# A change to a kernel

A Trainium2 kernel in raw Bass. Each change is traced through the code before it is run; then its result is given, and at the end why.

## The inputs

From the reference program:

~~~python
kernel_name = 'mk_hybrid_d1_jaxref_r4_a3fcd7'
~~~

The reference program's inputs, by name, type and shape:

~~~text
L0_attn_a_hidden_states: float32 [8, 512, 256]
L0_attn_a_Wq: float32 [256, 256]
L0_attn_a_bq: float32 [256]
L0_attn_a_Wk: float32 [256, 256]
L0_attn_a_bk: float32 [256]
L0_attn_a_Wv: float32 [256, 256]
L0_attn_a_bv: float32 [256]
L0_attn_a_Wo: float32 [256, 256]
L0_attn_a_bo: float32 [256]
L0_attn_b_conv_w: float32 [256, 1, 4]
L0_attn_b_conv_b: float32 [256]
L0_attn_b_x_proj_dt_w: float32 [64, 256]
L0_attn_b_dt_proj_w: float32 [256, 64]
L0_attn_b_dt_proj_b: float32 [256]
L0_attn_b_B_proj_w: float32 [16, 256]
L0_attn_b_C_proj_w: float32 [16, 256]
L0_attn_b_A_log: float32 [256, 16]
L0_attn_b_D_param: float32 [256]
L0_ffn_router_w: float32 [256, 8]
L0_ffn_w1: float32 [8, 256, 512]
L0_ffn_w3: float32 [8, 256, 512]
L0_ffn_w2: float32 [8, 512, 256]
~~~

## The kernel

This version passes the check below. Parts that the changes do not touch are left out, as marked.

~~~python
from contextlib import ExitStack
from dataclasses import dataclass
import concourse.bass as bass
from concourse import mybir
F32 = mybir.dt.float32
BF16 = mybir.dt.bfloat16
I32 = mybir.dt.int32
ALU = mybir.AluOpType
ACT = mybir.ActivationFunctionType
AX = mybir.AxisListType
P = 128
B, S, H = 8, 512, 256
NH, HD = 16, 16
T = B * S
NT = T // P
QT = S // P
HC = H // P
E, F = 8, 512
# ... lines 19 to 24 left out
ROUTED = 2 * T
CAP = T + P
MTILES = ROUTED // P + E - 1
MTILES += MTILES % 2
SPARE = MTILES - ROUTED // P
ROWS = E * CAP + SPARE * P
# ... lines 31 to 36 stand in the diff
AHEAD_OF_TWO = 20
PAUSE = 6
LOADED_FIRST = 5
INSIDE = LATE + AHEAD_OF_TWO
XR = 4
# ... lines 42 to 45 left out
HX = H + 1 + E
# ... lines 47 to 53 left out
CF_IOTA = 3 * P
CF_FRESH = CF_IOTA + QT * E
# ... lines 56 to 58 left out
CF_N = CF_TB + MTILES * E
# ... lines 60 to 63 left out
def build_attention(nc, sems, x, cf, cb, d, eps, way, rest, x_rest, x_kept, kept):
# ... lines 65 to 71 left out
    with ExitStack() as ctx:
        def sb(name, shape, dt=F32):
            return ctx.enter_context(nc.sbuf_tensor(name, shape, dt))
        def ps(name, shape):
            return ctx.enter_context(nc.psum_tensor(name, shape, F32))
        used = []
        def sem(name):
            used.append(sems.enter_context(nc.semaphore(name)))
            return used[-1]
# ... lines 81 to 89 left out
        xh = sb("at_xh", [P, QT, H])
        xT = sb("at_xT", [P, HC, S])
# ... lines 92 to 103 left out
        attnT = sb("attnT", [P, HC, S])
# ... lines 105 to 107 left out
        O = ps("O", [P, 512])
        misc = [ps(f"misc{i}", [P, 512]) for i in range(2)]
        w_in = sem("w_in")
# ... lines 111 to 145 left out
        aT_evac = sem("aT_evac")
        wo_psum = sem("wo_psum")
# ... lines 148 to 154 stand in the diff
                project(b, b)
                values(b, b)
# ... lines 157 to 174 left out
        def _(sp):
# ... lines 176 to 219 left out
            def keep(b):
# ... lines 221 to 223 left out
                sp.dma_start(x_kept[:, bass.ds(QT * b, QT), :], x[:, bass.ds(QT * b, QT), :]).then_inc(kept, 16)
            def attend(b, par, nxt, more):
# ... lines 226 to 229 left out
                if more:
                    store_parts(b + 2, par)
# ... lines 232 to 238 stand in the diff
            def norm(b):
                pass
# ... lines 241 to 255 left out
            for i in range(2):
                for c in range(HC):
                    nc.gpsimd.tensor_copy(wqkvo[:, i, c, :].rearrange("p (m e g) -> p m e g", m=HC, e=HD),
# ... lines 259 to 265 stand in the diff
                act.wait_ge(var_ready, b + 1)
# ... lines 267 to 269 left out
            def turned(b):
                for c in range(HC):
                    act.wait_ge(xT_psum, HC * b + c + 1)
                    nc.scalar.copy(xT[:, c, :], misc[1 - c][:, :]).then_inc(xT_ready, 1)
# ... lines 274 to 343 left out
        def _(dve):
# ... lines 345 to 408 left out
            def attend(b, par, nxt, more):
                for h in range(NH):
# ... lines 411 to 419 left out
                    if not isinstance(b, int) or b >= 1:
# ... lines 421 to 427 left out
                            way.choose(dve, b - 1)
# ... lines 429 to 435 stand in the diff
                    pair = misc[1 - n][:, :].rearrange("p (i e) -> p i e", i=2)
                    nc.vector.tensor_tensor(xb, xb, pair, ALU.add).then_inc(wo_evac, 1)
                    dve.wait_ge(wo_evac, 2 * b + n + 1)
                    nc.vector.tensor_tensor(
                        xb, xb, obias[:, :].rearrange("p (a e) -> p a e", a=1).to_broadcast([P, 2, H]),
                        ALU.add).then_inc(wo_sum, 1)
# ... lines 442 to 448 left out
            dve.wait_ge(w_in, 16 * NW)
# ... lines 450 to 454 left out
            way.choose(dve, B - 1)
# ... lines 456 to 463 stand in the diff
                pe.wait_ge(xh_ready, b + 1)
                if isinstance(b, int) and b < 2:
# ... lines 466 to 525 left out
            def scores(b, par, h, ahead):
                for n, kts in enumerate(((0,), (1,), (2, 3))):
# ... lines 528 to 531 left out
                    at = 0
# ... lines 533 to 564 left out
            def attend(b, par, nxt, more):
                pe.wait_ge(m_stacked, 16 * SPLITS * (b + 1))
                for h in range(NH):
# ... lines 568 to 597 left out
                        turn_heads(b, h // 4 - 1, more)
                    if nxt and h == MAXIMA_SLOT:
# ... lines 600 to 605 stand in the diff
                for c in range(HC):
                    for i in range(QT):
                        last = nc.tensor.transpose(misc[1 - c][:, i * P:(i + 1) * P], attn[:, i, c * P:(c + 1) * P], ident)
# ... lines 609 to 619 left out
            pe.wait_ge(w_in, 16 * NW)
            pe.wait_ge(by_dim, 2 * HC)
            pe.wait_ge(ones_set, 6)
            pe.wait_ge(way.router_in, 16)
            schedule(pe, norm, project, values, maxima, attend)
            pe.wait_ge(wo_evac, 2 * B)
# ... lines 626 to 632 stand in the diff
    act.wait_ge(step, 2 * count + 1)
    for i in range(QT):
        last = nc.scalar.activation(shift[:, i:i + 1], mv[:, i, 0:1], ACT.Identity, scale=minus[:, i:i + 1])
    last.then_inc(step, 1)
    act.wait_ge(step, 2 * count + 2)
# ... lines 638 to 641 left out
class Router:
    CHOOSE, PLACE, WEIGH = 12, 9, 5
    def __init__(self, nc, keep_sems, keep, tag, cf, eps, zero, xs, scattered, first=None):
        def sb(name, shape, dt=F32):
            return keep.enter_context(nc.sbuf_tensor(f"{tag}_{name}", shape, dt))
        self.tag, self.zero, self.scattered = tag, zero, scattered
        self.router = sb("router", [P, HC, E])
        self.tile_expert = sb("tile_expert", [P, MTILES], I32)
        self.tile_row = sb("tile_row", [P, MTILES], I32)
        self.free = sb("free", [P, E])
        tables = {"tile_expert_f": [P, MTILES], "tcmp": [P, MTILES, E], "tsum": [P, MTILES],
                  "padded": [P, E], "ends": [P, E], "delta": [P, E], "padf": [P, E]}
        self.tables = first.tables if first else {name: sb(name, shape) for name, shape in tables.items()}
        self.tile_expert_f, self.tcmp, self.tsum = (self.tables[name] for name in ("tile_expert_f", "tcmp", "tsum"))
# ... lines 656 to 664 stand in the diff
        self.ones = cf[:, CF_ONE:CF_ONE + P]
        self.iota = cf[:, CF_IOTA:CF_IOTA + QT * E].rearrange("p (t e) -> p t e", e=E)
        self.fresh = cf[:, CF_FRESH:CF_FRESH + QT * E]
        self.region = cf[:, CF_REGION:CF_REGION + E]
        self.part = cf[:, CF_PART:CF_PART + 1]
# ... lines 670 to 676 stand in the diff
        def sem(name):
            self.used.append(sems.enter_context(nc.semaphore(f"{self.tag}_{name}")))
            return self.used[-1]
# ... lines 680 to 688 stand in the diff
        self.rstd = sb("rstd", [P, QT])
# ... lines 690 to 702 stand in the diff
        self.pick = sb("pick", [P, QT])
        self.both = sb("both", [P, QT, E])
        self.total = sb("total", [P, E, QT])
# ... lines 706 to 719 stand in the diff
        self.rstd_ready = sem("rstd_ready")
        self.xh_ready = sem("xh_ready")
# ... lines 722 to 724 left out
        self.by_expert = sem("by_expert")
# ... lines 726 to 732 left out
        self.gap_ready = sem("gap_ready")
        self.ratio_ready = sem("ratio_ready")
# ... lines 735 to 743 stand in the diff
        dve.wait_ge(self.step_end, 1)
        for i in range(2):
            for t in range(QT):
                nc.vector.tensor_scalar(self.xh[i][:, t, ROW_ID:ROW_ID + 1], self.part, float((QT * (i - 2) + t) * P), None,
                                        ALU.add).then_inc(self.row_ready, 1)
# ... lines 749 to 773 left out
        def then(ins):
            nonlocal k
            self._then(dve, ins, r, k)
            k += 1
# ... lines 778 to 793 left out
    def place(self, dve, r, par):
        nc = self.nc
        k = self.CHOOSE
        def then(ins):
            nonlocal k
            self._then(dve, ins, r, k)
            k += 1
        flat = "p e t -> p (e t)"
        dve.wait_ge(self.counted, r + 1)
        then(nc.vector.tensor_copy(self.total[:, :, :], self.count_bank[:, 256:256 + QT * E].rearrange("p (t e) -> p e t", e=E)))
        then(nc.vector.tensor_tensor_scan(self.run[:, :, :].rearrange(flat), self.fresh, self.total[:, :, :].rearrange(flat), 0.0,
# ... lines 805 to 812 stand in the diff
                                      self.run[:, :, :].rearrange("p e t -> p t e"), ALU.add)
        ins.then_inc(self.placed, 1)
# ... lines 815 to 819 left out
        nc.vector.tensor_copy(self.slot_now[par][:, :, :], self.slotf[:, :, :]).then_inc(self.slot_ready, 1)
    def weigh(self, dve, r, par):
        nc = self.nc
        k = self.CHOOSE + self.PLACE
        def then(ins):
            nonlocal k
            self._then(dve, ins, r, k)
            k += 1
# ... lines 828 to 838 left out
        nc.vector.tensor_scalar(row_id, row_id, float(2 * QT * P), None, ALU.add).then_inc(self.row_ready, 1)
        nc.vector.tensor_tensor(row_w, row_w, self.tmp[:, :, :], ALU.add).then_inc(self.row_ready, 1)
    def _then_end(self, dve, ins):
# ... lines 842 to 852 stand in the diff
            self._then_end(dve, ins)
        def over_levels(a):
            return a.rearrange("p (l e) -> p l e", l=1).to_broadcast([P, NL, E])
# ... lines 856 to 873 stand in the diff
        then(nc.vector.tensor_tensor(starts[:, :, :], ends[:, :, :], count[:, :, :], ALU.subtract))
        then(nc.vector.tensor_tensor(off[:, :, :], before, starts[:, :, :], ALU.subtract))
        then(nc.vector.scalar_tensor_tensor(out=off[:, :, :], in0=over_levels(self.region), scalar=1.0 / P, in1=off[:, :, :],
# ... lines 877 to 880 left out
        then(nc.vector.tensor_copy(self.found["none"][:, :], own[:, NL - 1, E - 1:E]))
        then(nc.vector.tensor_tensor(own[:, :, :], open_[:, :, :], own[:, :, :], ALU.subtract))
        then(nc.vector.tensor_tensor(off[:, :, :], off[:, :, :], own[:, :, :], ALU.mult))
        then(nc.vector.tensor_reduce(self.found["off"][:, :], flat(off[:, :, :]), AX.X, ALU.add))
        then(nc.vector.tensor_tensor(own[:, :, :], own[:, :, :], over_levels(self.iota[:, 0, :]), ALU.mult))
        then(nc.vector.tensor_reduce(self.found["expert"][:, :], flat(own[:, :, :]), AX.X, ALU.add))
        then(nc.vector.tensor_tensor(self.found["expert"][:, :], self.found["expert"][:, :], self.found["none"][:, :], ALU.subtract))
        then(nc.vector.tensor_scalar(self.found["shift"][:, :], ends[:, NL - 1, E - 1:E], -1.0, float(E * CAP // P), ALU.mult, ALU.add))
        then(nc.vector.tensor_tensor(self.found["shift"][:, :], self.found["shift"][:, :], self.found["none"][:, :], ALU.mult))
        then(nc.vector.tensor_tensor(self.found["row"][:, :], self.found["off"][:, :], self.part, ALU.add))
        then(nc.vector.tensor_tensor(self.found["row"][:, :], self.found["row"][:, :], self.found["shift"][:, :], ALU.add))
        nc.vector.tensor_scalar(self.wide[:, 0, :], self.ident[:, 0:MTILES], self.found["expert"][:, 0:1], None,
# ... lines 893 to 915 stand in the diff
        self.nc.tensor.matmul(bank[:, 288:288 + 2 * MTILES], self.ones,
                              self.wide.rearrange("p k t -> p (k t)"), start=True, stop=True).then_inc(self.tables_wide, 1)
# ... lines 918 to 935 left out
    def turn(self, pe, r, par, cs=range(HC)):
# ... lines 937 to 964 left out
    def count(self, pe, r):
# ... lines 966 to 969 left out
    def _tick(self, n):
        return self.nc.gpsimd.tensor_tensor(self.tick[:, n:n + 1], self.part, self.part, ALU.mult)
    def start_pool(self, pool):
        for i in range(2):
            self._tick(1).then_inc(self.xh_free, 1)
            pool.wait_ge(self.xh_free, i + 1)
    def scatter(self, pool, r, par):
        pool.wait_ge(self.slot_ready, r + 1)
        pool.wait_ge(self.row_ready, 2 * QT + 2 * (r + 1))
        self._tick(0)
        for c in range(2):
            for i in range(QT):
                pool.indirect_dma_start(out=self.xs, out_offset=bass.IndirectOffsetOnAxis(ap=self.slot_now[par][:, c, i:i + 1], axis=0),
                                        in_=self.xh[par][:, i, :], in_offset=None).then_inc(self.scattered, 16)
# ... lines 984 to 996 stand in the diff
        def sb(name, shape, dt=F32):
            return ctx.enter_context(nc.sbuf_tensor(f"{tag}_{name}", shape, dt))
        def ps(name, shape):
            return ctx.enter_context(nc.psum_tensor(f"{tag}_{name}", shape, F32))
        def sem(name):
            return sems.enter_context(nc.semaphore(f"{tag}_{name}"))
# ... lines 1003 to 1006 left out
        tick = sb("ex_tick", [P, 1])
        part = cf[:, CF_PART:CF_PART + 1]
        xT = [sb(f"exT{i}", [P, HC, P]) for i in range(2)]
# ... lines 1010 to 1013 left out
        xT_p = ps("xT_p", [P, 512])
# ... lines 1015 to 1017 left out
        out_p = [ps(f"out_p{i}", [P, 512]) for i in range(2)]
# ... lines 1019 to 1032 left out
        def rows_of(eng, m, t):
            row = eng.value_load(tile_row[0:1, bass.ds(t, 1)], min_val=0, max_val=ROWS - P)
# ... lines 1035 to 1037 left out
        def _(sp):
            for e in range(E):
                if e:
# ... lines 1041 to 1046 stand in the diff
                sp.sem_clear(used)
        @block.gpsimd
        def _(pool):
            def add_rows(t, n):
# ... lines 1051 to 1053 left out
                nc.gpsimd.tensor_tensor(tick[:, :], part, part, ALU.mult).then_inc(ticked, 1)
                pool.indirect_dma_start(out=total, out_offset=bass.IndirectOffsetOnAxis(ap=row_id[:, n:n + 1], axis=0),
                                        in_=yo[:, n, :], in_offset=None, bounds_check=T - 1, oob_is_err=False,
                                        compute_op=ALU.add).then_inc(stored[n], 16)
            def settled(round_, n):
                pool.wait_ge(stored[n], 16 * (round_ + 1))
            for n in range(LB):
                pool.dma_start(xin[:, n, :], rows_of(pool, xs, n)).then_inc(loaded[n], 16)
            def turn_over(t, n, round_, before):
                pool.wait_ge(x_turned, t + 1)
                pool.wait_ge(row_read, t + 1)
                pool.dma_start(xin[:, n, :], rows_of(pool, xs, t + LB)).then_inc(loaded[n], 16)
# ... lines 1066 to 1073 stand in the diff
            for n in range(LB):
                settled(n_tiles // LB - 1 if n else n_tiles // LB - 2, (n - 1) % LB)
                add_rows(n_tiles - LB + n, n)
            settled(n_tiles // LB - 1, LB - 1)
        @block.scalar
        def _(act):
            nc.scalar.preload_act_table(ACT.Silu)
            def copy_x(t, par):
                act.wait_ge(x_turned, t + 1)
                nc.scalar.copy(xT[par][:, :, :], xT_p[:, 0:HC * P].rearrange("p (c t) -> p c t", c=HC)).then_inc(xT_ready, 1)
# ... lines 1084 to 1097 left out
        def _(dve):
            def known(t, n, round_):
# ... lines 1100 to 1102 left out
                nc.vector.tensor_tensor(row_w[:, n, :], xin[:, n, ROW_W:ROW_W + E], e, ALU.mult).then_inc(row_read, 1)
                dve.wait_ge(row_read, t + 1)
                nc.vector.tensor_reduce(row_share[:, n:n + 1], row_w[:, n, :], AX.X, ALU.add).then_inc(row_known, 1)
            def put_out(it, t, par, n):
                dve.wait_ge(out_done, t + 1)
                dve.wait_ge(row_known, t + 1)
                nc.vector.tensor_scalar(yo[:, n, :], out_p[par][:, 0:H], row_share[:, n:n + 1], None, ALU.mult).then_inc(y_ready, 1)
            def gated(t, par):
# ... lines 1111 to 1117 stand in the diff
                put_out(0, n - 1, (n - 1) % 2, n - 1)
            def round_(it):
                for n in range(LB):
                    gated(LB * it + n, n % 2)
                    m = (n - 1) % LB
                    if n:
                        dve.wait_ge(stored[m], 16 * it)
                        known(LB * it + n - 1, m, it)
                    else:
                        if not isinstance(it, int):
                            dve.wait_ge(stored[m], 16 * (it - 1))
# ... lines 1129 to 1137 left out
        def _(pe):
# ... lines 1139 to 1165 left out
                    last = nc.tensor.transpose(hT_p[:, c, :], hid[par][:, c * P:(c + 1) * P], ident)
                last.then_inc(h_turned, 1)
            def down(t, par):
                e = nc.tensor.value_load(tile_expert[0:1, bass.ds(t, 1)], min_val=0, max_val=E - 1)
                pe.wait_ge(hT_ready, t + 1)
                if not isinstance(t, int) or t >= 2:
                    pe.wait_ge(y_ready, t - 1)
                for c in range(FC):
                    last = nc.tensor.matmul(out_p[par][:, 0:H], hT[par][:, c, :], w2[:, e, c, :], start=c == 0, stop=c == FC - 1)
                last.then_inc(out_done, 1)
# ... lines 1176 to 1181 stand in the diff
                    turn_h(t, n % 2)
                    gate_up(t + 1, (n + 1) % 2)
                    turn_x(t + 2, n % 2, (n + 2) % LB, it + (n + 2) // LB)
# ... lines 1185 to 1203 left out
class MambaWeights:
    def __init__(self, nc, sems, ctx, d, cb_in):
        def sb(name, shape, dt=F32):
            return ctx.enter_context(nc.sbuf_tensor(f"ma_{name}", shape, dt))
# ... lines 1208 to 1216 left out
        self.w_in = sems.enter_context(nc.semaphore("ma_w_in"))
        self.d, self.cb_in = d, cb_in
    def load(self, sp):
        d, w_in = self.d, self.w_in
# ... lines 1221 to 1230 left out
def build_mamba(nc, sems, cf, weights, eps, x_kept, back, way2, x_out, kept, ffn1, ffn2):
# ... lines 1232 to 1234 left out
    with ExitStack() as ctx:
        def sb(name, shape, dt=F32):
            return ctx.enter_context(nc.sbuf_tensor(f"ma_{name}", shape, dt))
        def ps(name, shape):
            return ctx.enter_context(nc.psum_tensor(f"ma_{name}", shape, F32))
        def sem(name):
            return sems.enter_context(nc.semaphore(f"ma_{name}"))
        convw, convb, wdt, wdt2, dtb = weights.convw, weights.convb, weights.wdt, weights.wdt2, weights.dtb
        wbc, spread, A, D, w_in = weights.wbc, weights.spread, weights.A, weights.D, weights.w_in
# ... lines 1244 to 1250 left out
        shift = sb("shift", [P, QT])
        xh = sb("xh", [P, QT, H])
# ... lines 1253 to 1272 left out
        pp = ps("pp", [P, 512])
        tile_g = ps("tile_g", [P, 512])
        tile_u = ps("tile_u", [P, 512])
# ... lines 1276 to 1293 left out
        t_known = sem("t_known")
# ... lines 1295 to 1302 left out
        t_out = sem("t_out")
# ... lines 1304 to 1307 left out
        def at(b):
# ... lines 1309 to 1345 left out
        y_ready = sem("y_ready")
# ... lines 1347 to 1353 stand in the diff
            states(-1, 1, True, True)
# ... lines 1355 to 1379 left out
        def _(sp):
# ... lines 1381 to 1401 left out
            def load_rows(i):
# ... lines 1403 to 1405 left out
                row = sp.value_load(source(i).tile_row[0:1, number(i):number(i) + 1], min_val=0, max_val=ROWS - P)
# ... lines 1407 to 1428 left out
            sp.wait_ge(way2.tables_ready, 1)
            sp.wait_ge(way2.scattered, 16 * 2 * QT * (FULL_AT[0] + 1))
            load_first(LATE)
            for i in range(LATE, LATE + NX - 1):
# ... lines 1433 to 1439 stand in the diff
            def soft(b, par):
                pool.wait_ge(log_z, b + 1)
                if not isinstance(b, int) or b >= 2:
# ... lines 1443 to 1448 left out
                nc.gpsimd.tensor_tensor(mag[:, :, :], mag[:, :, :], ez[:, :, :], ALU.add).then_inc(soft_step, 1)
                pool.wait_ge(soft_step, 3 * b + 3)
                nc.gpsimd.tensor_tensor(dt[par][:, :, :], mag[:, :, :], pos[:, :, :], ALU.add).then_inc(dt_ready, 1)
# ... lines 1452 to 1511 left out
            schedule(pool, {}, prepare, start, states)
# ... lines 1513 to 1519 stand in the diff
            act.wait_ge(w_in, 16 * NW)
            nc.scalar.activation(A[:, :, :], A[:, :, :], ACT.Exp).then_inc(a_exp, 1)
            def inv_std(b, par):
# ... lines 1523 to 1529 left out
                normalize_on_act(nc, act, xh, x, at(b), mv, rstd, minus, shift, shift_step, b).then_inc(xh_ready, 1)
# ... lines 1531 to 1643 left out
        def _(dve):
# ... lines 1645 to 1697 left out
            def states(b, par, nxt, more):
                for n in range(NS):
# ... lines 1700 to 1711 left out
                    if b == FULL_AT[0] + 2:
                        if n == 1:
                            dve.wait_ge(t_known, LATE)
# ... lines 1715 to 1720 stand in the diff
                            dve.wait_ge(y_added, HC * b)
                            nc.vector.memset(pause[:, :], 0.0)
# ... lines 1723 to 1742 left out
                for c in range(HC):
                    dve.wait_ge(y_turned, HC * b + c + 1)
                    xb = x[:, at(b):at(b) + QT, c * P:(c + 1) * P]
                    nc.vector.tensor_tensor(xb, xb, yp[:, c, :].rearrange("p (i e) -> p i e", i=QT), ALU.add).then_inc(y_added, 1)
# ... lines 1747 to 1749 left out
            way2.stats(dve, B - 1)
            way2.choose(dve, B - 1)
# ... lines 1752 to 1761 stand in the diff
                def step(b, par):
                    pe.wait_ge(xh_ready, b + 1)
# ... lines 1764 to 1864 left out
                counts = [tile_step(b, 0) for b in range(2, B)] + [tile_step(B - 1, ROUTE_LAST["count"])]
# ... lines 1866 to 1873 left out
            def count(r, g):
# ... lines 1875 to 1924 left out
            pe.wait_ge(w_in, 16 * NW)
            pe.wait_ge(way2.router_in, 16)
# ... lines 1927 to 1933 left out
            way2.turn(pe, B - 1, (B - 1) % 2)
# ... lines 1935 to 1942 stand in the diff
        w1 = sb("w1", [P, E, HC, F])
        w3 = sb("w3", [P, E, HC, F])
# ... lines 1945 to 1951 stand in the diff
    x_out = out.rearrange("b s h -> (b s) h").rearrange(token_major, p=P)
    xs1 = nc.dram_tensor("expert_rows_f1", [ROWS, HX], F32).ap()
    xs2 = nc.dram_tensor("expert_rows_f2", [ROWS, HX], F32).ap()
    total = nc.dram_tensor("after_ffn", [T, H], F32).ap()
    x_kept = total.rearrange(token_major, p=P)
    out_rows = out.rearrange("b s h -> (b s) h")
    with ExitStack() as sems, ExitStack() as ctx:
        cf = ctx.enter_context(nc.sbuf_tensor("cf", [P, CF_N], F32))
        cb = ctx.enter_context(nc.sbuf_tensor("cb", [P, CB_SEL], BF16))
        eps = ctx.enter_context(nc.sbuf_tensor("eps", [P, 1], F32))
        zero = ctx.enter_context(nc.sbuf_tensor("zero", [P, 1, HX], F32))
        x_rest = sems.enter_context(nc.semaphore("x_rest"))
# ... lines 1964 to 1966 left out
        pool_dmas = [(sems.enter_context(nc.semaphore(f"scattered_{tag}")),
                      [sems.enter_context(nc.semaphore(f"stored_{tag}_{i}")) for i in range(LB)],
                      sems.enter_context(nc.semaphore(f"kept_{tag}"))) for tag in ("f1", "f2")]
        back = [sems.enter_context(nc.semaphore(f"back_{i}")) for i in range(XR)]
        part_in = sems.enter_context(nc.semaphore("part_in"))
        def router(keep, tag, xs, pool_dmas, first=None):
            return Router(nc, sems, keep, tag, cf, eps, zero, xs, pool_dmas[0], first)
        with ExitStack() as keep1, ExitStack() as keep2, ExitStack() as keep3:
            way1 = router(keep1, "f1", xs1, pool_dmas[0])
            way2 = router(keep2, "f2", xs2, pool_dmas[1], way1)
            with ExitStack() as attention_sems:
                with ExitStack() as keep_x:
                    x = keep_x.enter_context(nc.sbuf_tensor("x", [P, NT, H], F32))
                    with nc.Block() as block:
# ... lines 1981 to 1991 left out
                        def _(dve):
# ... lines 1993 to 1996 left out
                            nc.vector.tensor_scalar(zero[:, 0, ROW_ID:ROW_ID + 1], cf[:, CF_PART:CF_PART + 1], float(T), None,
                                                    ALU.add).then_inc(zeroed, 1)
                    with nc.Block() as block:
                        @block.sync
                        def _(sp):
                            for way in (way1, way2):
                                sp.dma_start(way.router[:, :, :], ffn_in[0].rearrange("(c p) e -> p c e", p=P)).then_inc(way.router_in, 16)
                            sp.wait_ge(cleared, 32)
                    rest = [(x[:, QT:2 * QT, :], x_in[:, QT:2 * QT, :]), (x[:, 2 * QT:, :], x_in[:, 2 * QT:, :])]
# ... lines 2006 to 2018 stand in the diff
    cf[:, CF_ID:CF_ID + P] = np.eye(P)
    cf[:, CF_TRI:CF_TRI + P] = i[:, None] < i[None, :]
    cf[:, CF_ONE:CF_ONE + P] = 1
    cf[:, CF_IOTA:CF_IOTA + QT * E] = np.tile(np.arange(E) - E, QT)
    cf[:, CF_FRESH:CF_FRESH + QT * E] = np.tile(np.arange(QT) > 0, E)
# ... lines 2024 to 2034 left out
def kernel(**inputs):
# ... lines 2036 to 2043 left out
    at = {k: a["L0_attn_a_" + k] for k in ("Wq", "bq", "Wk", "bk", "Wv", "bv", "Wo", "bo")}
    ma = {k: a["L0_attn_b_" + k] for k in ("conv_w", "conv_b", "x_proj_dt_w", "dt_proj_w", "dt_proj_b",
                                           "B_proj_w", "C_proj_w", "A_log", "D_param")}
    cf, cb = _tables(_np, _ml.bfloat16)
    attention = {k: at[k].T for k in ("Wq", "Wk", "Wv", "Wo")}
    attention.update(bqk=_np.concatenate([at["bq"], at["bk"]]).reshape(2 * HC, P).T, bv=at["bv"], bo=at["bo"])
# ... lines 2050 to 2058 left out
    def dram(name, v):
        v = _np.ascontiguousarray(v)
        arrays[f"in_{name}_dram"] = v
        return nc.dram_tensor(f"in_{name}_dram", v.shape, _mybir.dt.from_np(v.dtype), kind="ExternalInput").ap()
# ... lines 2063 to 2066 left out
    ffn_in = [dram(k, v) for k, v in ffn.items()]
# ... lines 2068 to 2071 left out
~~~

## The check

Each version is built for the chip and then run in the instruction-level simulator with its race detector on. The run must end, and the outputs must be finite and agree with the reference within bounds. A version can fail by a data race, a semaphore race, a deadlock, NaN or inf, wrong values, a read of memory that it has not written, or a refusal by the build. The simulator fills memory that was never written with NaN and refuses most reads of bytes that still belong to an earlier tile.

## Change 1, to the kernel above

~~~diff
--- before.py
+++ after.py
@@ -31,6 +31,8 @@
 LB = 4
 DONE_AT = (1, 2, 3, 4, 5, 6, 7)
 FULL_AT = (3, B - 1)
+LEVELS = (1,) + DONE_AT
+HEAD_OF_ONE, HEAD_OF_TWO = 8, 5
 EARLY = 24
 LATE = MTILES - EARLY
 PER_BATCH = 8
@@ -148,7 +150,7 @@
         wo_sum = sem("wo_sum")
         wo_evac = sem("wo_evac")
         NW = 5
-        way.begin(sems, ctx, x, B, [misc[1], misc[0]], misc[0], attnT, level_at=DONE_AT)
+        way.begin(sems, ctx, x, B, [misc[1], misc[0]], misc[0], attnT, level_at=LEVELS)
         def schedule(eng, norm, project, values, maxima, attend):
             for b in range(2):
                 norm(b)
@@ -232,7 +234,6 @@
                     stack(b + 2, par)
             schedule(sp, norm, project, values, maxima, attend)
             keep(B - 1)
-            way.finish_sp(sp)
             sp.wait_ge(kept, 16 * B)
         @block.gpsimd
         def _(pool):
@@ -259,7 +260,6 @@
                                           qk32[:, i, c * H:(c + 1) * H].rearrange("p (m g e) -> p m e g", m=HC, e=HD)).then_inc(by_dim, 1)
             way.start_pool(pool)
             schedule(pool, norm, project, values, maxima, attend)
-            way.scatter(pool, B - 1, (B - 1) % 2)
         @block.scalar
         def _(act):
             def norm(b):
@@ -429,7 +429,11 @@
                         if h == 4:
                             way.place(dve, b - 1, 1 - par)
                             way.weigh(dve, b - 1, 1 - par)
+                if b == B - 1:
+                    way.find_tiles(dve, 1)
                 group(b, NH // 4 - 1)
+                if b == B - 1:
+                    way.read_tables(dve, O)
                 for n in range(2):
                     dve.wait_ge(wo_psum, 2 * b + n + 1)
                     xb = x[:, bass.ds(QT * b + 2 * n, 2), :]
@@ -456,8 +460,6 @@
             way.place(dve, B - 1, (B - 1) % 2)
             way.weigh(dve, B - 1, (B - 1) % 2)
             way.find_pads(dve)
-            way.find_tiles(dve, len(DONE_AT))
-            way.read_tables(dve, misc[0])
         @block.tensor
         def _(pe):
             def turn_tokens(b):
@@ -600,6 +602,8 @@
                         turn_maxima(b + 1)
                 weigh(b, par, NH - 2)
                 turn_heads(b, NH // 4 - 1, more)
+                if b == B - 1:
+                    way.widen_tables(pe, O, 1)
                 pe.wait_ge(o_read, NH // 4 * (b + 1))
                 if nxt:
                     pe.wait_ge(mT_evac, b + 2)
@@ -626,7 +630,6 @@
             way.turn(pe, B - 1, (B - 1) % 2)
             way.logits(pe, B - 1)
             way.count(pe, B - 1)
-            way.widen_tables(pe, misc[0], 1)
     return used + way.used
 def normalize_on_act(nc, act, to, x, at, mv, rstd, minus, shift, step, count):
     nc.scalar.activation(minus[:, :], rstd[:, :], ACT.Identity, scale=-1.0).then_inc(step, 1)
@@ -656,9 +659,20 @@
         self.is_expert = self.tcmp
         self.padded, self.ends, self.delta, self.padf = (self.tables[name] for name in ("padded", "ends", "delta", "padf"))
         self.pads = sb("pads", [P, E], I32)
-        self.router_in, self.step_end, self.pads_ready, self.pads_in = (
+        NL = len(LEVELS)
+        self.xh = first.xh if first else [sb(f"xh{i}", [P, QT, HX]) for i in range(2)]
+        self.slot_now = first.slot_now if first else [sb(f"slot_now{i}", [P, 2, QT], I32) for i in range(2)]
+        self.tick = first.tick if first else sb("tick", [P, 2])
+        self.levels = first.levels if first else sb("levels", [P, NL, E])
+        self.tiles_to = first.tiles_to if first else sb("tiles_to", [P, 1 + NL, E])
+        self.cell = first.cell if first else {name: sb(f"cell_{name}", [P, NL, E])
+                                              for name in ("count", "ends", "starts", "off", "own")}
+        self.found = first.found if first else {name: sb(f"found_{name}", [P, 1]) for name in ("off", "expert", "none", "row", "shift")}
+        self.wide = self.tcmp[:, MTILES - 2 * MTILES // E:, :].rearrange("p a b -> p (a b)").rearrange("p (k t) -> p k t", k=2)
+        self.router_in, self.step_end, self.pads_ready, self.pads_in, self.cells_ready, self.tables_wide, self.tables_ready = (
             keep_sems.enter_context(nc.semaphore(f"{tag}_{name}"))
-            for name in ("router_in", "step_end", "pads_ready", "pads_in"))
+            for name in ("router_in", "step_end", "pads_ready", "pads_in", "cells_ready", "tables_wide", "tables_ready"))
+        self.plans, self.ends_done = 0, 1
         self.nc, self.eps, self.xs = nc, eps, xs
         self.ident = cf[:, CF_ID:CF_ID + P]
         self.earlier = cf[:, CF_TRI:CF_TRI + P]
@@ -670,7 +684,7 @@
         self.tiles = cf[:, CF_TB:CF_TB + MTILES * E].rearrange("p (t e) -> p t e", e=E)
     def rows_of(self, r):
         return QT * (r % self.depth)
-    def begin(self, sems, ctx, x, depth, turn_banks, logit_bank, xT=None, level_at=(), full_first=False, count_bank=None):
+    def begin(self, sems, ctx, x, depth, turn_banks, logit_bank, xT=None, level_at=(), by_expert=False, count_bank=None):
         nc = self.nc
         def sb(name, shape, dt=F32):
             return ctx.enter_context(nc.sbuf_tensor(f"{self.tag}_{name}", shape, dt))
@@ -680,9 +694,7 @@
         self.used = []
         self.turn_banks, self.logit_bank = turn_banks, logit_bank
         self.count_bank = logit_bank if count_bank is None else count_bank
-        self.x, self.depth, self.level_at, self.full_first = x, depth, level_at, full_first
-        self.plans, self.ends_done = 0, 1
-        NL = len(level_at)
+        self.x, self.depth, self.level_at = x, depth, level_at
         self.stats_ = sb("stats", [P, QT, 6])
         self.mv = sb("mv", [P, QT, 2])
         self.lnvar = sb("lnvar", [P, QT])
@@ -690,13 +702,12 @@
         self.pause = sb("pause", [P, 1])
         self.minus = sb("minus", [P, QT])
         self.shift = sb("shift", [P, QT])
-        self.xh = [sb(f"xh{i}", [P, QT, HX]) for i in range(2)]
         self.gap = sb("gap", [P, QT])
         self.ratio = sb("ratio", [P, QT])
         self.share = [sb(f"share{c}", [P, QT]) for c in range(2)]
         self.xT = sb("xT", [P, HC, S]) if xT is None else xT
         self.lg = sb("lg", [P, QT, E])
-        self.lgT = sb("lgT", [E, S]) if full_first else None
+        self.lgT = sb("lgT", [E, S]) if by_expert else None
         self.top = [sb(f"top{c}", [P, QT]) for c in range(2)]
         self.hot = [sb(f"hot{c}", [P, QT, E]) for c in range(2)]
         self.tmp = sb("tmp", [P, QT, E])
@@ -706,14 +717,6 @@
         self.run = sb("run", [P, E, QT])
         self.place_ = sb("place", [P, QT, E])
         self.slotf = sb("slotf", [P, 2, QT])
-        self.slot_now = [sb(f"slot_now{i}", [P, 2, QT], I32) for i in range(2)]
-        self.tick = sb("tick", [P, 2])
-        if level_at:
-            self.levels = sb("levels", [P, NL, E])
-            self.tiles_to = sb("tiles_to", [P, 1 + NL, E])
-            self.cell = {name: sb(f"cell_{name}", [P, NL, E]) for name in ("count", "ends", "starts", "off", "open", "own")}
-            self.found = {name: sb(f"found_{name}", [P, 1]) for name in ("off", "expert", "none", "row", "shift")}
-            self.wide = self.tcmp[:, 0:2 * MTILES // E, :].rearrange("p a b -> p (a b)").rearrange("p (k t) -> p k t", k=2)
         self.stat_done = sem("stat_done")
         self.var_ready = sem("var_ready")
         self.ln_done = sem("ln_done")
@@ -735,9 +738,6 @@
         self.row_ready = sem("row_ready")
         self.xh_free = sem("xh_free")
         self.level_kept = sem("level_kept")
-        self.cells_ready = sem("cells_ready")
-        self.tables_wide = sem("tables_wide")
-        self.tables_ready = sem("tables_ready")
     def start_dve(self, dve):
         nc = self.nc
         nc.vector.tensor_copy(self.free[:, :], self.region).then_inc(self.step_end, 1)
@@ -805,8 +805,9 @@
                                           ALU.mult, ALU.add))
         then(nc.vector.tensor_tensor(self.run[:, :, :], self.run[:, :, :],
                                      self.free[:, :].rearrange("p (e a) -> p e a", a=1).to_broadcast([P, E, QT]), ALU.add))
-        if r in self.level_at:
-            nc.vector.tensor_copy(self.levels[:, self.level_at.index(r), :], self.run[:, :, QT - 1]).then_inc(self.level_kept, 1)
+        for i, at in enumerate(self.level_at):
+            if at == r:
+                nc.vector.tensor_copy(self.levels[:, i, :], self.run[:, :, QT - 1]).then_inc(self.level_kept, 1)
         then(nc.vector.tensor_copy(self.free[:, :], self.run[:, :, QT - 1]))
         then(nc.vector.tensor_tensor(self.run[:, :, :], self.run[:, :, :], self.total[:, :, :], ALU.subtract))
         ins = nc.vector.tensor_tensor(self.place_[:, :, :], self.count_bank[:, 128:128 + QT * E].rearrange("p (t e) -> p t e", e=E),
@@ -842,11 +843,19 @@
         self.ends_done += 1
         ins.then_inc(self.step_end, 1)
         dve.wait_ge(self.step_end, self.ends_done)
+    def rotate_tables(self, dve, loaded_first, first, upto):
+        nc = self.nc
+        def then(ins):
+            self._then_end(dve, ins)
+        now = slice(first, upto)
+        then(nc.vector.tensor_scalar(self.tsum[:, now], self.tile_expert_f[:, now], float(loaded_first - E), -float(E), ALU.is_ge, ALU.mult))
+        then(nc.vector.tensor_tensor(self.tsum[:, now], self.tsum[:, now], self.tile_expert_f[:, now], ALU.add))
+        then(nc.vector.tensor_scalar(self.tile_expert[:, now], self.tsum[:, now], float(2 * E - loaded_first), None, ALU.add))
     def find_pads(self, dve):
         nc = self.nc
         self._then_end(dve, nc.vector.tensor_tensor(self.padf[:, :], self.free[:, :], self.part.to_broadcast([P, E]), ALU.add))
         nc.vector.tensor_copy(self.pads[:, :], self.padf[:, :]).then_inc(self.pads_ready, 1)
-    def find_tiles(self, dve, NL):
+    def find_tiles(self, dve, NL, kept=True):
         nc = self.nc
         CELLS = NL * E
         def then(ins):
@@ -856,18 +865,16 @@
         def flat(a):
             return a.rearrange("p l e -> p (l e)")
         count, ends, starts, off, open_, own = (self.cell[name][:, 0:NL, :]
-                                                for name in ("count", "ends", "starts", "off", "open", "own"))
-        dve.wait_ge(self.level_kept, NL)
+                                                for name in ("count", "ends", "starts", "off", "count", "own"))
+        if kept:
+            dve.wait_ge(self.level_kept, NL)
         upto, before = self.tiles_to[:, 1:1 + NL, :], self.tiles_to[:, 0:NL, :]
         nc.vector.memset(self.tiles_to[:, 0, :], 0.0)
         then(nc.vector.tensor_tensor(upto, self.levels[:, 0:NL, :], over_levels(self.region), ALU.subtract))
         half = (P - 1) / (2.0 * P)
-        if self.full_first:
-            then(nc.vector.tensor_scalar(self.tiles_to[:, 1, :], self.tiles_to[:, 1, :], 1.0 / P, -half, ALU.mult, ALU.add))
-            if NL > 1:
-                then(nc.vector.tensor_scalar(self.tiles_to[:, 2:1 + NL, :], self.tiles_to[:, 2:1 + NL, :], 1.0 / P, half, ALU.mult, ALU.add))
-        else:
-            then(nc.vector.tensor_scalar(upto, upto, 1.0 / P, half, ALU.mult, ALU.add))
+        then(nc.vector.tensor_scalar(self.tiles_to[:, 1, :], self.tiles_to[:, 1, :], 1.0 / P, -half, ALU.mult, ALU.add))
+        if NL > 1:
+            then(nc.vector.tensor_scalar(self.tiles_to[:, 2:1 + NL, :], self.tiles_to[:, 2:1 + NL, :], 1.0 / P, half, ALU.mult, ALU.add))
         then(nc.vector.tensor_scalar(upto, upto, MAGIC, MAGIC, ALU.add, ALU.subtract))
         then(nc.vector.tensor_tensor(count[:, :, :], upto, before, ALU.subtract))
         then(nc.vector.tensor_tensor_scan(flat(ends[:, :, :]), self.ones[:, 0:CELLS], flat(count[:, :, :]), 0.0, ALU.mult, ALU.add))
@@ -893,23 +900,25 @@
                                 ALU.mult).then_inc(self.cells_ready, 1)
         nc.vector.tensor_scalar(self.wide[:, 1, :], self.ident[:, 0:MTILES], self.found["row"][:, 0:1], None,
                                 ALU.mult).then_inc(self.cells_ready, 1)
-    def read_tables(self, dve, bank, loaded_first=0):
+    def read_tables(self, dve, bank, loaded_first=0, first=0):
         nc = self.nc
         def then(ins):
             self._then_end(dve, ins)
         self.plans += 1
         dve.wait_ge(self.tables_wide, self.plans)
         wide = bank[:, 288:288 + 2 * MTILES].rearrange("p (k t) -> p k t", k=2)
+        expert, row = wide[:, 0, first:], wide[:, 1, first:]
         if loaded_first:
-            then(nc.vector.tensor_scalar(self.tsum[:, :], wide[:, 0, :], float(loaded_first - E), -float(E), ALU.is_ge, ALU.mult))
-            then(nc.vector.tensor_tensor(self.tsum[:, :], self.tsum[:, :], wide[:, 0, :], ALU.add))
-            then(nc.vector.tensor_scalar(self.tile_expert[:, :], self.tsum[:, :], float(2 * E - loaded_first), None, ALU.add))
+            then(nc.vector.tensor_scalar(self.tsum[:, first:], expert, float(loaded_first - E), -float(E), ALU.is_ge, ALU.mult))
+            then(nc.vector.tensor_tensor(self.tsum[:, first:], self.tsum[:, first:], expert, ALU.add))
+            then(nc.vector.tensor_scalar(self.tile_expert[:, first:], self.tsum[:, first:], float(2 * E - loaded_first), None, ALU.add))
         else:
-            then(nc.vector.tensor_scalar(self.tile_expert[:, :], wide[:, 0, :], float(E), None, ALU.add))
-        then(nc.vector.tensor_copy(self.tile_expert_f[:, :], wide[:, 0, :]))
-        then(nc.vector.tensor_scalar(self.tile_row[:, :], wide[:, 1, :], float(P), None, ALU.mult))
-        nc.vector.tensor_tensor(self.is_expert[:, :, :], self.iota[:, 0:1, :].to_broadcast([P, MTILES, E]),
-                                self.tile_expert_f[:, :].rearrange("p (t a) -> p t a", a=1).to_broadcast([P, MTILES, E]),
+            then(nc.vector.tensor_scalar(self.tile_expert[:, first:], expert, float(E), None, ALU.add))
+        then(nc.vector.tensor_copy(self.tile_expert_f[:, first:], expert))
+        then(nc.vector.tensor_scalar(self.tile_row[:, first:], row, float(P), None, ALU.mult))
+        n = MTILES - first
+        nc.vector.tensor_tensor(self.is_expert[:, first:, :], self.iota[:, 0:1, :].to_broadcast([P, n, E]),
+                                self.tile_expert_f[:, first:].rearrange("p (t a) -> p t a", a=1).to_broadcast([P, n, E]),
                                 ALU.is_equal).then_inc(self.tables_ready, 1)
     def widen_tables(self, pe, bank, plan):
         pe.wait_ge(self.cells_ready, 2 * plan)
@@ -984,13 +993,22 @@
         pool.wait_ge(self.scattered, 16 * 2 * QT * (r + 1))
         self._tick(1).then_inc(self.xh_free, 1)
         pool.wait_ge(self.xh_free, r + 3)
+    def scatter_last(self, pool, par):
+        self._tick(0)
+        for c in range(2):
+            for i in range(QT):
+                pool.indirect_dma_start(out=self.xs, out_offset=bass.IndirectOffsetOnAxis(ap=self.slot_now[par][:, c, i:i + 1], axis=0),
+                                        in_=self.xh[par][:, i, :], in_offset=None).then_inc(self.scattered, 16)
+    def last_landed(self, pool):
+        pool.wait_ge(self.scattered, 16 * 2 * QT * B)
+        pool.wait_ge(self.pads_in, 16 * E)
+        pool.wait_ge(self.tables_ready, 2)
     def finish_sp(self, sp):
         sp.wait_ge(self.pads_ready, 1)
         for e in range(E):
             row = sp.value_load(self.pads[0:1, e:e + 1], min_val=0, max_val=E * CAP - P)
             sp.dma_start(self.xs[bass.ds(row, P), :], self.zero[:, 0, :]).then_inc(self.pads_in, 16)
-        sp.wait_ge(self.pads_in, 16 * E)
-def build_experts(nc, sems, tag, cf, weights, weights_in, w_in, xs, total, tile_expert, tile_row, is_expert, stored, clear, load_next, n_tiles, loaded_first):
+def build_experts(nc, sems, tag, cf, weights, weights_in, w_in, xs, total, tile_expert, tile_row, is_expert, stored, clear, load_next, n_tiles, loaded_first, way, levels, head, first):
     ident = cf[:, CF_ID:CF_ID + P]
     w1, w3, w2 = weights
     with ExitStack() as ctx:
@@ -1041,6 +1059,8 @@
                     sp.wait_ge(w_in, 48 * e)
                 for w, w_dram in zip(weights, weights_in):
                     sp.dma_start(w[:, e], w_dram[(e + loaded_first) % E].rearrange("(c p) f -> p c f", p=P)).then_inc(w_in, 16)
+                if e == 0:
+                    way.finish_sp(sp)
             if load_next:
                 load_next(sp)
             for used in clear:
@@ -1066,8 +1086,13 @@
                 if before is not None:
                     settled(before, (n - 1) % LB)
                 add_rows(t, n)
+            way.scatter_last(pool, (B - 1) % 2)
             for n in range(LB):
+                if n == head - LB:
+                    way.last_landed(pool)
                 turn_over(n, n, 0, 0 if n else None)
+            if head == 2 * LB:
+                way.last_landed(pool)
             with pool.Fori(1, n_tiles // LB - 1) as it:
                 for n in range(LB):
                     turn_over(LB * it + n, n, it, it if n else it - 1)
@@ -1111,7 +1136,9 @@
                 dve.wait_ge(up_done, t + 1)
                 dve.wait_ge(silu_done, t + 1)
                 nc.vector.tensor_tensor(hid[par][:, :], gate[par][:, :], up_p[par][:, :], ALU.mult).then_inc(hid_ready, 1)
+            way.find_tiles(dve, levels, kept=False)
             gated(0, 0)
+            way.read_tables(dve, xT_p, loaded_first, first + head)
             for n in range(1, LB):
                 gated(n, n % 2)
                 known(n - 1, n - 1, 0)
@@ -1176,6 +1203,7 @@
             turn_x(0, 0, 0, 0)
             gate_up(0, 0)
             turn_x(1, 1, 1, 0)
+            way.widen_tables(pe, xT_p, 2)
             def round_(it):
                 for n in range(LB):
                     t = LB * it + n
@@ -1347,7 +1375,7 @@
         y_turned = sem("y_turned")
         y_added = sem("y_added")
         NW = 9
-        way2.begin(sems, ctx, x, XR, [pp, pp], pp, level_at=FULL_AT, full_first=True, count_bank=tile_u)
+        way2.begin(sems, ctx, x, XR, [pp, pp], pp, level_at=FULL_AT, by_expert=True, count_bank=tile_u)
         def schedule(eng, norm, prepare, start, states):
             for n in sorted(norm):
                 norm[n](0, 0)
@@ -1433,7 +1461,6 @@
                 load_rows(i)
             load_tiles(LATE, INSIDE)
             keep(B - 1)
-            way2.finish_sp(sp)
             sp.wait_ge(kept, 16 * B)
         @block.gpsimd
         def _(pool):
@@ -1513,7 +1540,6 @@
             for i in range(added_by(tile_step(B, 0)), INSIDE):
                 add_rows(i)
             pool.wait_ge(t_stored, 16 * INSIDE)
-            way2.scatter(pool, B - 1, (B - 1) % 2)
         @block.scalar
         def _(act):
             nc.scalar.preload_act_table_set(LN_EXP)
@@ -1715,6 +1741,7 @@
                             way2.find_tiles(dve, 1)
                         if n == 3:
                             way2.read_tables(dve, tile_u)
+                            way2.rotate_tables(dve, LOADED_FIRST, AHEAD_OF_TWO, AHEAD_OF_TWO + HEAD_OF_TWO)
                     between(n, b, par, nxt, more, norm, {})
                     if b >= 1:
                         if n == slot(b, "stats"):
@@ -1752,10 +1779,6 @@
             way2.place(dve, B - 1, (B - 1) % 2)
             way2.weigh(dve, B - 1, (B - 1) % 2)
             way2.find_pads(dve)
-            dve.wait_ge(t_known, INSIDE)
-            dve.wait_ge(t_out, INSIDE)
-            way2.find_tiles(dve, len(FULL_AT))
-            way2.read_tables(dve, pp, LOADED_FIRST)
         @block.tensor
         def _(pe):
             def turn(c):
@@ -1935,8 +1958,7 @@
             way2.logits_by_expert(pe, B - 1)
             way2.turn_logits(pe, B - 1)
             count(B - 1, tile_step(B, 0))
-            way2.widen_tables(pe, pp, 2)
-def build_ffn(nc, sems, tag, cf, weights_in, xs, total, way, stored, clear=(), load_next=None, first=0, n_tiles=MTILES, loaded_first=0):
+def build_ffn(nc, sems, tag, cf, weights_in, xs, total, way, stored, clear=(), load_next=None, first=0, n_tiles=MTILES, loaded_first=0, levels=1, head=LB):
     with ExitStack() as ctx:
         def sb(name, shape):
             return ctx.enter_context(nc.sbuf_tensor(f"{tag}_{name}", shape, F32))
@@ -1945,7 +1967,7 @@
         w2 = sb("w2", [P, E, FC, H])
         w_in = sems.enter_context(nc.semaphore(f"{tag}_w_in"))
         build_experts(nc, sems, tag, cf, (w1, w3, w2), weights_in[1:], w_in, xs, total, way.tile_expert[:, first:], way.tile_row[:, first:],
-                      way.is_expert[:, first:, :], stored, clear, load_next, n_tiles, loaded_first)
+                      way.is_expert[:, first:, :], stored, clear, load_next, n_tiles, loaded_first, way, levels, head, first)
 def build_layers(nc, hidden, cf_in, cb_in, attention_in, mamba_in, ffn_in, out):
     token_major = "(t p) h -> p t h"
     x_in = hidden.rearrange("b s h -> (b s) h").rearrange(token_major, p=P)
@@ -2006,13 +2028,14 @@
                     used = build_attention(nc, attention_sems, x, cf, cb, attention_in, eps, way1, rest, x_rest, x_kept,
                                            pool_dmas[0][2])
                 weights = MambaWeights(nc, sems, keep3, mamba_in, cb_in)
-                build_ffn(nc, sems, "f1", cf, ffn_in, xs1, total, way1, pool_dmas[0][1], used, weights.load, 0, EARLY)
+                build_ffn(nc, sems, "f1", cf, ffn_in, xs1, total, way1, pool_dmas[0][1], used, weights.load, 0, EARLY, levels=len(LEVELS),
+                          head=HEAD_OF_ONE)
             late1 = LateExperts(ffn_in[1:], xs1, total, way1.tile_expert, way1.tile_row, way1.is_expert)
             late2 = LateExperts(ffn_in[1:], xs2, out_rows, way2.tile_expert, way2.tile_row, way2.is_expert)
             build_mamba(nc, sems, cf, weights, eps, x_kept, back, way2, x_out, pool_dmas[1][2], late1, late2)
             keep3.close()
             build_ffn(nc, sems, "f2", cf, ffn_in, xs2, out_rows, way2, pool_dmas[1][1], first=AHEAD_OF_TWO, n_tiles=MTILES - AHEAD_OF_TWO,
-                      loaded_first=LOADED_FIRST)
+                      loaded_first=LOADED_FIRST, levels=len(FULL_AT), head=HEAD_OF_TWO)
 def _tables(np, bf16):
     i = np.arange(P)
     cf = np.zeros((P, CF_N), np.float32)
~~~

### Trace

1. The diff in order.
 - Constants: `LEVELS = (1,) + DONE_AT` (8 entries), `HEAD_OF_ONE, HEAD_OF_TWO = 8, 5`.
 - Attention: SP loses `finish_sp`, Pool loses the last `scatter`. DVE gains `find_tiles(dve, 1)` and `read_tables(dve, O)` at b = 7, and PE gains `widen_tables(pe, O, 1)`. The tail plan on misc[0] goes.
 - Router: `xh`, `slot_now`, `tick`, `levels`, `tiles_to`, `cell` and `found` become long-lived and shared by both routers. `open` becomes `count`, `wide` moves to the end of `tcmp`, and three semaphores become persistent.
 - `place` can store one batch at two levels. `rotate_tables`, `scatter_last`, `last_landed` and a `first` argument are new.
 - Experts: SP runs `finish_sp`, Pool runs the last scatter, DVE runs the second plan, and PE widens into `xT_p`.
 - Mamba: the last scatter, pads and plan leave; five entries are rotated.

2. Shapes. ROUTED = 8192, so MTILES = 64 + 7 = 71, made even: 72. `2 * MTILES // E` = 18, so `wide` is rows 54 to 71 of `tcmp`, 144 elements, viewed as [2, 72]. The bank slice is 288:432, inside 512. The cells hold 8 × 8 = 64 columns, within the 128 ones. These fit.

3. Are eight tiles known early in f1? Batches 0 and 1 give 2048 rows, or 16 tiles. Eight fractions below one are dropped, so the floors sum above 8, hence at least 9; 8 are used. In f2, four batches give 32 tiles and at least 25 floors; 20 + 5 = 25 are used. Level 0 is identical in both plans, so the order of these tiles does not change.

4. Does the level store fire correctly? `LEVELS` has batch 1 at indices 0 and 1, so r = 1 writes both, then r = 2 to 7 fill 2 to 7. Attention's plan waits `level_kept` ≥ 1, met by index 0. The second plan passes `kept=False` in a later block, after the DVE stream that wrote the levels. Way2 writes indices 0 and 1 before f2 reads two levels.

5. `open_` now aliases `count`. The printed uses of `count` end with `starts = ends - count`; `open_` is read afterwards by `own = open_ - own`. The line that writes `open_` is left out; no printed line needs the old count after that point.

6. Rotation. `tile_expert_f` holds e − 8. For e = 6 the test ≥ −3 gives −8, the sum is −10, and +11 yields 1 = e − 5. For e = 2: −6 + 11 = 5, and (5 + 5) mod 8 = 2. The slot matches `(e + loaded_first) % E`.

7. Scatter and pads. The removed `scatter` waited on `slot_ready` and `row_ready`; `scatter_last` has neither, but the DVE wrote those buffers in the preceding Block and they now outlive it. `last_landed` waits scattered 16·8·8 = 1024, pads 128 and `tables_ready` 2. In f1, n = 4 never occurs in the first loop, so the wait comes after tiles 4 to 7 are requested and before tile 8. In f2 it precedes tile 5. Early loads read full tiles, whose slots the last batch does not write.

8. Who orders the readers of the rewritten tables? PE reaches `gate_up(8)` after `turn_x(8)`, whose rows Pool requested only after `tables_ready` 2. The internal waits of `turn_x` are left out, but its data needs `loaded`. `read_tables` starts at entry 8 or 25, so the head entries are not overwritten. `wide` occupies rows 54 to 71, outside f1's rows 0 to 23; in f2 it is consumed before `read_tables` rewrites it.

9. Deadlock in f1? DVE runs `find_tiles` with only its own `step_end` waits, raising `cells_ready` from 2 to 4. PE runs `turn_x(0)`, `gate_up(0)`, `turn_x(1)`, then widens; DVE needs `gate_up(0)` for `gated(0, 0)`, then `tables_wide` 2. Pool needs `row_read` 4 first, which follows `read_tables`. No printed cycle appears.

10. Bank O in attention. PE widens after `turn_heads(b, 3, more)` but before `pe.wait_ge(o_read, NH // 4 * (b + 1))`. Is O still being read then? The bodies of `weigh`, `turn_heads` and `group` are left out, so whether O has been emptied cannot be settled here.

11. Bank `xT_p` in the experts is settled further by printed lines. It is one tile of [P, 512] fp32, 2048 bytes, one bank. ACT does `act.wait_ge(x_turned, t + 1)` and then reads `xT_p[:, 0:HC * P]`, columns 0 to 255. PE does `turn_x(1, 1, 1, 0)` and next `way.widen_tables(pe, xT_p, 2)`, writing columns 288 to 431. Its only wait is `cells_ready` ≥ 4, raised by DVE and independent of ACT.

12. Is the copy of tile 1 ordered with that matmul? `x_turned` = 2 releases ACT as soon as the transposes finish, and `xT_ready` = 2, the sign that ACT is done, is not awaited before the matmul. The copy of tile 0 is over by then if `turn_x(1)` protects the bank, but tile 1's copy is open. Bytes are disjoint; the bank and all four quadrants are the same. The Trainium skill's PSUM page states that a TensorE write against a ScalarE read of one bank and quadrant collides even at disjoint columns.

13. A further pair there: DVE's `read_tables(dve, xT_p, ...)` reads columns 288 to 431, while ACT's tile 1 copy reads the same bank. `gated(0, 0)` waits `silu_done` 1, which does not show that copy 1 is finished. PE's `turn_x(2)` follows `turn_h(0)` and `gate_up(1)`; the printed lines add no `tables_ready` wait before it either, although the DVE reads are short by comparison.

14. Space: about 10 KB per partition newly persists into the expert blocks (`xh` 8480 bytes, cells 1280, others under 700). The total cannot be formed from the printed lines.

15. Weighing: arithmetic, head sizes and waits on tables hold up. The weak place is the second plan borrowing `xT_p` while ACT still copies tile 1 out of it, with no ordering wait printed. Overlap depends on when `cells_ready` arrives relative to the first weights; a pass remains possible if the detector sees only bytes. The likeliest failure is an unordered PSUM bank access.

Verdict before the run: it fails with a data race (chance of passing: 46 in 100).

### Result

The version failed with a data race.

~~~text
PsumBankConflict: PSUM bank conflict (core 0): Activation READ(f1_xT_p) and the earlier PE WRITE(f1_xT_p) both use PSUM bank 0, partitions 0-31, and nothing orders them: the earlier instruction is PE instruction #3194 and engine Activation is only synchronized with PE instructions through #3193.
Prior Instruction I-8893 :  PE Matmult wait:S[f1_cells_ready]>=4 out=[dt.float32@f1_xT_p_set+288:[[512, 128], [1, 144]]] in=[dt.float32@f1_tcmp_set+432:[[576, 128], [1, 144]], dt.float32@cf_set+256:[[1033, 128], [1, 128]]] start_tensor_calc=True stop_tensor_calc=True tile_size=(128, 128) tile_position=(0, 0)  update:S[f1_tables_wide]++1
Current Instruction I-8575 : ACT TensorCopy wait:S[f1_ex_x_turned]>=R[Activation_tmp_8572] out=[dt.float32@f1_exT1_set:[[256, 128], [1, 256]]] in=[dt.float32@f1_xT_p_set:[[512, 128], [1, 256]]]  update:S[f1_ex_xT_ready]++1
~~~

## Trying a fix

Step 12 found this fault: PE #3194 is the `widen_tables` matmul on `f1_xT_p`, and Activation, synchronized through #3193, is copying tile 1. The repair needs a bank ACT is not reading; `out_p[1]` also removes step 13's pair, in f1 and f2.

~~~diff
--- before.py
+++ after.py
@@ -1139,5 +1139,5 @@
             way.find_tiles(dve, levels, kept=False)
             gated(0, 0)
-            way.read_tables(dve, xT_p, loaded_first, first + head)
+            way.read_tables(dve, out_p[1], loaded_first, first + head)
             for n in range(1, LB):
                 gated(n, n % 2)
@@ -1204,5 +1204,5 @@
             gate_up(0, 0)
             turn_x(1, 1, 1, 0)
-            way.widen_tables(pe, xT_p, 2)
+            way.widen_tables(pe, out_p[1], 2)
             def round_(it):
                 for n in range(LB):
~~~

PE first needs `out_p[1]` in `down(1)`, whose data depends on `gated(1, 1)`; DVE issues that after `read_tables`, whose PSUM reads it awaits through `step_end`. The slice ends at column 432 of 512, and no allocation or wait is added. A left-out user of `out_p` is unlikely. The larger risk is a second fault, in the shared tables, the late scatter or f2, hidden by this early stop. A pass is somewhat likelier than not. Chance of passing: 68 in 100.

The patched version passed the check.

The pass confirms that `out_p[1]` is free for the second plan in both expert blocks; the patched version was not run on a chip. The patch cures the fault without a new wait and gives up no part of the change. Another bank was not the only repair, as the try says: a PE wait for `xT_ready` at 2 before `widen_tables` would also put the matmul after the copy, but the transposes of tile 2 into `xT_p` would then still need an order after DVE's reads. The order before `down(1)` rests on its data, through left-out lines of `turn_h`. The checked runs reported nothing against the similar loan of `O`, so no other place to mend is shown.

## Why change 1 failed

The rule, printed by the check, is that two engines' accesses to one PSUM bank and partition range need an order, whatever columns they use. Before the change each router's last plan used `misc[0]` or `pp`, ahead of the expert blocks. On a chip the overlap can do harm: the PSUM page of the Trainium skill measured a collision error and mostly wrong reads for this pairing (not run).

The trace in hindsight. The forecast of the trace was right, and by the real cause. Steps 11 and 12 decided it. One detail is false: step 13 has DVE reading columns 288 to 431, but the slices from `first` skip 8 entries of each half in f1 and 25 in f2, so it reads 296 to 359 and 368 to 431 in f1, and 313 to 359 and 385 to 431 in f2; the bank is the same.

Step 10 left bank O open because lines were left out; the patched version keeps that use, and the simulator reported no race there. Step 13's DVE read of `xT_p` beside the copy was a second candidate; the patched version no longer has it. Step 15's doubt whether the detector sees only bytes is settled: the check goes by bank. Step 9's absence of a cycle agrees with the pass, and so does step 14's open space total, since the build was not refused.

To carry over. When a matmul borrows unused columns of a PSUM tile, check every other engine that may still read or write that bank in the same partitions: a wait on the producer of the matmul's operands does not by itself order it after a copy of the earlier transposes.
